# A change to a kernel

A Trainium2 kernel in raw Bass. Each change is traced through the code before it is run; then its result is given, and at the end why.

## The kernel

This version passes the check below. Parts that the changes do not touch are left out, as marked.

~~~python
import concourse.bass as bass
from concourse import mybir
from contextlib import ExitStack
def build_program(nc, x, src, dst, etype, eweight, conv_w, conv_b, lin_w, lin_b, bases, w_comp, out):
    fp32, bf16 = mybir.dt.float32, mybir.dt.bfloat16
    i32, u32 = mybir.dt.int32, mybir.dt.uint32
    ALU = mybir.AluOpType
    ACT = mybir.ActivationFunctionType
    AX = mybir.AxisListType
    ds = bass.ds
    P = 128
    N, D = x.shape
    E = src.shape[0]
    LAYERS = conv_w.shape[0]
    RELS, NB = w_comp.shape
    BLK = 125
    NBLK = N // BLK
    ROWL = E // BLK
    TILES = -(-E // P)
    TPB = 33
    BT = 3
# ... lines 22 to 30 stand in the diff
    PAIRS = DH * DN // 2
    DC = TS + TS % 2
    EC = DC + PAIRS
# ... lines 34 to 40 stand in the diff
    QW = BW * NBLK
    WIN = 256
# ... lines 43 to 46 left out
    NSMP = E // SSTEP // BLK
    GRP = 4
    GN = GRP * BW
    NGRP = -(-(N // BW) // GRP)
    CH = 480
# ... lines 52 to 54 left out
    CW = [CH] * (NCH - 1) + [N - CH * (NCH - 1)]
# ... lines 56 to 60 left out
    WN = 48
    WBACK = 21
    LO = [P * j // TPB - WBACK for j in range(TPB)]
# ... lines 64 to 69 left out
    with ctx:
# ... lines 71 to 74 left out
        ps = ctx.enter_context(nc.psum_tensor("ps", [P, 8, 512], fp32))
        arena = sb("arena", [P, ADJ], bf16)
        hT = sb("hT", [P, N], fp32)
        dinv_all = sb("dinv_all", [P, N], fp32)
# ... lines 79 to 83 left out
        ident = sb("ident", [P, P], fp32)
# ... lines 85 to 96 left out
        def carve(byte, cols, dt, size):
            return arena[:, byte // 2:(byte + cols * size) // 2].bitcast(dt)
# ... lines 99 to 131 left out
        wposf = sb("wposf", [P, PG], fp32)
        wpos = sb("wpos", [P, PG], u32)
# ... lines 134 to 137 left out
                for a in range(2)] for s in range(SLOTS // 2)]
# ... lines 139 to 162 stand in the diff
        aggf = carve(120640, NB * P, fp32, 4).rearrange("p (b n) -> p b n", b=NB)
        aggD = carve(122688, NB * DN, fp32, 4).rearrange("p (b n) -> p b n", b=NB)
# ... lines 165 to 170 left out
        idxg = carve(124448, TPB, u32, 4)
        iota_w = carve(124608, CODES, fp32, 4)
        iota_l = carve(145280, BLK, fp32, 4)
        ystage = carve(125312, 2 * D, fp32, 4).rearrange("p (s d) -> p s d", s=2)
        ystageD = carve(126336, 2 * D, fp32, 4).rearrange("p (s d) -> p s d", s=2)
        gat = carve(127360, TPB * D, fp32, 4).rearrange("p (j d) -> p j d", j=TPB)
# ... lines 177 to 183 stand in the diff
        H4 = 12544
        g_h = [carve(H4 * l, N, fp32, 4) for l in range(LAYERS)]
        g_hs = carve(H4 * 3, N, fp32, 4)
        g_iota = carve(H4 * 4, N, fp32, 4)
        g_hot = carve(H4 * 5, N, fp32, 4)
        G0 = H4 * 6
        g_dst, g_src, g_w, g_ty = [carve(G0 + 3328 * a, TILES, dt, 4) for a, dt in enumerate((fp32, u32, fp32, fp32))]
# ... lines 191 to 250 left out
        s_back = [sem(f"reloaded{r}") for r in range(6)]
# ... lines 252 to 258 left out
        s_x1r = sem("x1_rows_loaded")
# ... lines 260 to 267 left out
        s_wjob = sem("node_windows_transposed")
        s_wev = sem("node_windows_copied")
        s_rel = sem("coefficients_of_layer_done")
        s_abs = sem("distances_ready")
        s_ho = sem("source_onehots_ready")
        s_md = sem("dense_moving_ready")
        s_sb = sem("quad_built")
        s_se = sem("quad_copied")
        s_dp = sem("dense_product_done")
        s_da = sem("dense_sum_copied")
        s_df = sem("dense_transformed")
        s_dv = sem("dense_variance")
        s_dsq = sem("dense_std")
        s_dy = sem("dense_normalised")
        s_dout = sem("dense_stored")
# ... lines 283 to 291 left out
        s_fv = sem("chunk_variance")
        s_fs = sem("chunk_std")
        s_y = sem("chunk_normalised")
        s_out = sem("chunk_stored")
# ... lines 296 to 325 left out
        def cover(j):
            need = min(N, (j + 1) * UBT * BLK)
# ... lines 328 to 333 stand in the diff
        GC = UBT * BLK
        GW = [min(N, GC * (c + 1)) - GC * c for c in range(NUB)]
        PASSES = 1 + LAYERS + NB
        def general_sp(sp):
# ... lines 338 to 342 left out
            sp.dma_start(g_bases[:, :, :], bases.rearrange("b i o -> i b o")).then_inc(e_ld, 16)
            sp.dma_start(g_linb[:, :], lin_b.rearrange("(o d) -> o d", o=1).broadcast_to([P, D])).then_inc(e_ld, 16)
# ... lines 345 to 353 left out
        def general_pool(pool):
            pool.wait_ge(s_x1d, 16 * NUB)
            nc.gpsimd.iota(g_iota[:, :], pattern=[[1, N]], base=0, channel_multiplier=0, allow_small_or_imprecise_dtypes=True).then_inc(e_io, 1)
# ... lines 357 to 371 left out
        def general_act(act):
            act.wait_ge(e_mm, TILES + 1)
            for c in range(NUB):
                ins = nc.scalar.activation(dinv_all[:, GC * c:GC * c + GW[c]], ps[:, c, 0:GW[c]], ACT.Sqrt, bias=onesf[:, 0:1])
# ... lines 376 to 395 left out
            def onehots(p):
                with dve.Fori(0, TILES) as t:
                    dve.wait_ge(e_mm, t + ((TILES + 1) * p + 1))
                    if p > 0:
                        V.tensor_copy(g_idx1[:, 0:1], g_src[:, ds(t, 1)]).then_inc(e_idx, 1)
                    if p <= LAYERS:
                        V.tensor_scalar(g_hot[:, :], g_iota[:, :], g_dst[:, ds(t, 1)], None, ALU.is_equal).then_inc(e_hot, 1)
                    else:
                        co = g_coef[:, ds(t, 1), p - 1 - LAYERS]
                        V.tensor_scalar(g_hot[:, :], g_iota[:, :], g_dst[:, ds(t, 1)], co, ALU.is_equal, ALU.mult).then_inc(e_hot, 1)
                dve.wait_ge(e_mm, (TILES + 1) * (p + 1))
# ... lines 407 to 463 left out
        def general_pe(pe):
# ... lines 465 to 508 left out
            for b in range(NB):
# ... lines 510 to 514 left out
                for j in range(NUB):
                    pe.wait_ge(e_lc, NUB * (1 + b) + j)
                    for q, s in enumerate(blocks_of(j)):
                        last = T.matmul(ps[0:BLK, 7, D * q:D * (q + 1)], g_hs[:, BLK * s:BLK * (s + 1)], g_bases[:, b, :], start=True, stop=True)
                    last.then_inc(e_lin, 1)
        @block.sync
        def _(sp):
# ... lines 522 to 532 left out
            sp.dma_start(compB[:, :], w_comp.rearrange("(o r) b -> o (r b)", o=1).broadcast_to([P, RELS * NB])).then_inc(s_wl, 16)
# ... lines 534 to 542 left out
            with nc.allow_non_contiguous_dma(reason="a column per row block"):
                sp.dma_start(dinv_col[0:BLK, :], dinv_d[0:N].rearrange("(s p) -> p s", p=BLK)).then_inc(s_dinvl, 16)
            sp.dma_start(dinv_all[:, :], dinv_d[0:N].rearrange("(o n) -> o n", o=1).broadcast_to([P, N])).then_inc(s_dinva, 16)
# ... lines 546 to 553 left out
            sp.dma_start(h_old[0], hT[:, :]).then_inc(s_hs, 16)
            A0 = NCH * (LAYERS - 1)
# ... lines 556 to 572 stand in the diff
                sp.dma_start(x1_d[b0 * BLK:b1 * BLK, :].rearrange("(s p) d -> p s d", p=BLK), xb[0:BLK, b0:b1, :]).then_inc(s_x1d, 16)
            FULL = P * (NCHK - 1)
            out_v = out[0:FULL, :].rearrange("(s p) d -> s p d", p=P)
            sp.wait_ge(s_flag, 1)
            covered = sp.value_load(flag[0:1, 0:1], min_val=0, max_val=1)
            with sp.If(covered == 1):
                sp.wait_ge(s_x1d, 16 * NUB)
# ... lines 580 to 595 stand in the diff
                sp.wait_ge(s_dout, 16 * DH)
# ... lines 597 to 674 left out
        def _(act):
# ... lines 676 to 695 left out
            for a in range(2):
                for q in range(3):
# ... lines 698 to 700 left out
                    for bb in range(nb):
                        ins = nc.scalar.copy(o[:, bb, :, :], ps[:, n % 7, 256 * bb:256 * bb + 256].rearrange("p (h g) -> p h g", h=2))
# ... lines 703 to 711 left out
            def write_block(c, i, slot):
# ... lines 713 to 715 left out
                at = i * (2 * GN) + slot * GN
                nc.scalar.copy(region[:, :, at:at + GN], ps[:, 3 + k % SLOTS, 0:GN * NBLK].rearrange("p (n s) -> p s n", s=NBLK), saturate=False).then_inc(s_ach, 1)
                counts = ps[:, 3 + k % SLOTS, 0:GN * NBLK]
                nc.scalar.activation(above[k % SLOTS], counts, ACT.Relu, bias=minus7[:, 0:1], accum_out=over[:, k:k + 1]).then_inc(s_adj, 1)
            def parts(l, t):
                if t < NUB:
                    b0, nb = blocks_of(t)[0], len(blocks_of(t))
                    act.wait_ge(s_uf, NUB * l + t + 1)
                    nc.scalar.copy(u[0:BLK, b0:b0 + nb, 0, :], work[0:BLK, t % 3, 0:nb * D].rearrange("p (s d) -> p s d", d=D)).then_inc(s_hi, 1)
                if 0 < t <= NUB:
                    b0, nb = blocks_of(t - 1)[0], len(blocks_of(t - 1))
                    act.wait_ge(s_r1, NUB * l + t)
                    nc.scalar.copy(u[0:BLK, b0:b0 + nb, 1, :], work[0:BLK, (t - 1) % 3, 0:nb * D].rearrange("p (s d) -> p s d", d=D)).then_inc(s_mid, 1)
# ... lines 729 to 747 left out
            for l in range(1, LAYERS):
                for t in range(NUB + 1):
                    parts(l, t)
# ... lines 751 to 757 stand in the diff
                if j < NUB:
                    b0, nb = blocks_of(j)[0], len(blocks_of(j))
                    act.wait_ge(s_var, j + 1)
                    nc.scalar.activation(rstd[0:BLK, b0:b0 + nb], mv[0:BLK, b0:b0 + nb, 1], ACT.Sqrt, bias=epst[0:BLK, 0:1]).then_inc(s_std, 1)
                if j > 0:
                    b0, nb = blocks_of(j - 1)[0], len(blocks_of(j - 1))
                    act.wait_ge(s_shift, j)
                    for q in range(b0, b0 + nb):
                        ins = nc.scalar.activation(xb[0:BLK, q, :], xb[0:BLK, q, :], ACT.Identity, bias=shift[0:BLK, q:q + 1], scale=rstd[0:BLK, q:q + 1])
                        ins.then_inc(s_x1, 1) if q == b0 + nb - 1 else ins.then_inc(s_ach, 1)
            act.wait_ge(s_flag, 1)
            covered = act.value_load(flag[0:1, 0:1], min_val=0, max_val=1)
            with act.If(covered == 1):
                act.wait_ge(s_zero, 4)
# ... lines 772 to 790 stand in the diff
                        else:
                            ins.then_inc(s_ach, 1)
                def root(c):
                    act.wait_ge(s_fv, c + 1)
                    nc.scalar.activation(fst[:, 8:9], fst[:, 7:8], ACT.Sqrt, bias=epst[:, 0:1]).then_inc(s_fs, 1)
                def root_dense(h):
                    act.wait_ge(s_dv, h + 1)
                    nc.scalar.activation(fstD[0:DN, 8:9], fstD[0:DN, 7:8], ACT.Sqrt, bias=epst[0:DN, 0:1]).then_inc(s_dsq, 1)
# ... lines 799 to 828 stand in the diff
                root_dense(DH - 1)
                root(NCHK - 1)
# ... lines 831 to 833 left out
        def _(dve):
            chain = [0]
            def link(ins):
                chain[0] = chain[0] + 1
                ins.then_inc(s_vch, 1)
                dve.wait_ge(s_vch, chain[0])
            def rolled(lo, hi, links, body):
                start = chain[0]
                with dve.Fori(lo, hi) as i:
                    chain[0] = (i - lo) * links + start
                    body(i)
                chain[0] = start + links * (hi - lo)
# ... lines 846 to 907 left out
            def onehots(k, pair, first, groups=2):
                if not first:
                    dve.wait_ge(s_blk, k - (SLOTS - 2))
                for a in range(2):
                    w = (P, QW)[a]
                    codes = sT[a][:, ds(k * 8, 8 * groups)].rearrange("p (j t) -> p j t", t=2)
                    V.tensor_tensor(hot[pair][a][:, 0:GRP * groups, 0:w, :], iota_v[:, None, 0:w, :].broadcast_to([P, GRP * groups, w, 2]),
                                    codes[:, :, None, :].broadcast_to([P, GRP * groups, w, 2]), ALU.is_equal).then_inc(s_hot, 1)
            def scaled(l, t):
# ... lines 917 to 920 left out
                bank = BANK0[t] if l == 0 else 5 + t % 3
# ... lines 922 to 941 left out
            def post(l, c):
                w, at = CW[c], CH * c
# ... lines 944 to 947 left out
                V.tensor_tensor(z, ps[:, agg_bank(l, c), 0:w], dinv_all[:, at:at + w], ALU.mult).then_inc(s_rd, 1)
                dve.wait_ge(s_rd, 2 * NCH * l + 2 * c + 1)
                V.tensor_scalar(m, z, b, 0.0, ALU.add, ALU.min).then_inc(s_rd, 1)
                dve.wait_ge(s_rd, 2 * NCH * l + 2 * c + 2)
                link(V.tensor_scalar(z, z, b, 0.0, ALU.add, ALU.max))
                link(V.tensor_tensor(h, h, z, ALU.add))
                dve.wait_ge(s_exp, NCH * l + c + 1)
# ... lines 955 to 967 stand in the diff
                        ins = V.scalar_tensor_tensor(cb, relw, s, cb, ALU.mult, ALU.add)
                    if r == RELS - 1 and b == NB - 1:
                        ins.then_inc(s_rel, 1)
                        dve.wait_ge(s_rel, 2 if dense else 1)
                    else:
                        link(ins)
            def windows():
                dve.wait_ge(s_wev, 4)
                dve.wait_ge(s_nid, 1)
                link(V.tensor_tensor(dstD[:, :], dstD[:, :], nodeD[:, :], ALU.subtract))
                link(V.tensor_scalar(insD[:, :], dstD[:, :], 0.0, None, ALU.is_ge))
                link(V.scalar_tensor_tensor(insD[:, :], dstD[:, :], 2.0, insD[:, :], ALU.is_lt, ALU.mult, accum_out=totals[:, 3:4]))
                link(V.tensor_tensor(wE[:, DC:EC], wE[:, DC:EC], insD[:, :], ALU.mult))
                link(V.tensor_scalar(srcHi[:, :], nloD[:, :], 0.5, 1.0 / BLK, ALU.add, ALU.mult))
# ... lines 982 to 988 stand in the diff
                if i == 1:
# ... lines 990 to 1015 left out
            dve.wait_ge(s_back[1], 48)
# ... lines 1017 to 1024 left out
            for c in range(NCH):
                post(L, c)
                if c == 0:
                    windows()
                    V.tensor_scalar(totals[:, 2:3], excess[:, :], 0.0, float(E) / P, ALU.is_equal, ALU.mult).then_inc(s_tot, 1)
                if c == 3:
                    dve.wait_ge(s_totp, 1)
                    link(V.tensor_scalar(flagf[0:1, 0:3], ps[0:1, 7, 0:3], float(E), None, ALU.is_equal))
# ... lines 1033 to 1043 stand in the diff
                    b0, nb = blocks_of(t)[0], len(blocks_of(t))
                    dve.wait_ge(s_lin, t + 1)
                    y = xb[0:BLK, b0:b0 + nb, :]
                    link(V.tensor_tensor(y, ps[0:BLK, 5 + t % 3, 0:nb * D].rearrange("p (s d) -> p s d", d=D), y, ALU.add))
                    for q in range(nb):
                        link(V.bn_stats(bnst[0:BLK, q, 0:6], xb[0:BLK, b0 + q, :]))
                    for q in range(nb):
                        ins = V.bn_aggr(mv[0:BLK, b0 + q, :], bnst[0:BLK, q, 0:6])
                        ins.then_inc(s_var, 1) if q == nb - 1 else link(ins)
                    dve.wait_ge(s_var, t + 1)
                if t > 0:
                    b0, nb = blocks_of(t - 1)[0], len(blocks_of(t - 1))
                    dve.wait_ge(s_std, t)
                    link(V.reciprocal(rstd[0:BLK, b0:b0 + nb], rstd[0:BLK, b0:b0 + nb]))
# ... lines 1058 to 1064 stand in the diff
            with dve.If(covered == 1):
                def indices(c, g, count=TPB):
                    a, w = GB[g], min(count, GB[g + 1]) - GB[g]
                    if w > 0:
                        V.tensor_copy(idxg[:, a:a + w], srcI[:, ds(c * TPB + a, w)]).then_inc(s_idx, 1)
# ... lines 1070 to 1072 left out
                def moving(c, q, head, n=BT):
                    if q >= MS:
                        dve.wait_ge(s_mu, c * TB + (q - MS + 1))
                    elif not head and q < TB % MS:
                        dve.wait_ge(s_mu, c * TB - (TB % MS - 1 - q))
# ... lines 1078 to 1094 stand in the diff
                def fold(c, batches=TB):
                    dve.wait_ge(s_mu, c * TB + batches)
                    link(V.tensor_tensor(acc[:, :], ps[:, 0, 0:NB * P], carry[:, :], ALU.add))
                    V.tensor_copy(carry[:, :], ps[:, 1, 0:NB * P]).then_inc(s_fold, 1)
                    dve.wait_ge(s_fold, c + 1)
                def stats(c):
# ... lines 1101 to 1105 left out
                    V.bn_aggr(fst[:, 6:8], fst[:, 0:6]).then_inc(s_fv, 1)
                def stats_dense(h):
                    dve.wait_ge(s_df, h + 1)
                    yv = ystageD[0:DN, 1, :]
                    link(V.tensor_tensor(yv, ps[0:DN, 3, 0:D], x1rD[0:DN, ds(h, 1), :].rearrange("p s d -> p (s d)"), ALU.add))
                    link(V.bn_stats(fstD[0:DN, 0:6], yv))
                    V.memset(fstD[0:DN, 10:11], 0.0)
                    V.bn_aggr(fstD[0:DN, 6:8], fstD[0:DN, 0:6]).then_inc(s_dv, 1)
                def norm_dense(h, first):
                    dve.wait_ge(s_dsq, h + 1)
                    link(V.reciprocal(fstD[0:DN, 9:10], fstD[0:DN, 8:9]))
                    if not first:
                        dve.wait_ge(s_dout, h * 16)
                    V.tensor_scalar(ystageD[0:DN, 0, :], ystageD[0:DN, 1, :], fstD[0:DN, 6:7], fstD[0:DN, 9:10], ALU.subtract, ALU.mult).then_inc(s_dy, 1)
                    dve.wait_ge(s_dy, h + 1)
                def norm(c, first):
                    dve.wait_ge(s_fs, c + 1)
                    link(V.reciprocal(fst[:, 9:10], fst[:, 8:9]))
                    if not first:
                        dve.wait_ge(s_out, c * 16)
# ... lines 1126 to 1164 stand in the diff
                norm_dense(DH - 1, False)
                stats(NCHK - 1)
                norm(NCHK - 1, False)
# ... lines 1168 to 1171 left out
        def _(pe):
            T = nc.tensor
            pe.wait_ge(s_const, 6)
            pe.wait_ge(s_cmp, NSMP)
            for b in range(UB):
                for k in range(NSMP):
                    last = T.matmul(ps[:, 7, b:b + 1], cmp[0:BLK, k, P * b:P * (b + 1)], ones[0:BLK, 0:1], start=(k == 0), stop=(k == NSMP - 1))
            last.then_inc(s_cnt, 1)
            n = 0
            def job(parts):
# ... lines 1182 to 1184 left out
                for o0, o1, src_ap, rows in parts:
                    last = T.transpose(ps[0:src_ap.shape[1], n % 7, o0:o1], src_ap, ident[0:rows, 0:rows])
                last.then_inc(s_job, 1)
# ... lines 1188 to 1234 left out
            def rows(l, c, s, first=False, end=False):
                for k in range(3):
                    last = one_row(l, c, s, k, first, end)
                return last
            def own_loops(l, c):
                lo, end = CH * c, CH * c + CW[c]
                while lo < end:
# ... lines 1242 to 1246 left out
                    lo = hi
# ... lines 1248 to 1276 left out
            for s in range(NBLK - 1):
# ... lines 1278 to 1283 stand in the diff
                for j in range(NUB):
                    pe.wait_ge(s_h, l * NCH + (cover(j) - NCH))
                    if j >= 3:
                        pe.wait_ge(s_uf, NUB * l + j - 2)
# ... lines 1288 to 1303 stand in the diff
                    for s in range(NBLK - 1):
                        if c == 0 and s % UBT == 0:
                            pe.wait_ge(s_u, NUB * l + s // UBT + 1)
                        rows(l, c, s, first=(s == 0))
# ... lines 1308 to 1310 left out
                    rows(l, c, NBLK - 1, end=True).then_inc(s_agg, 1)
# ... lines 1312 to 1318 stand in the diff
                    pe.wait_ge(s_var, j - 2)
                for q, s in enumerate(blocks_of(j)):
                    for k in range(LAYERS + 1):
                        hk = h_old[k] if k < LAYERS else hT
                        last = T.matmul(ps[0:BLK, 5 + j % 3, D * q:D * (q + 1)], hk[:, BLK * s:BLK * (s + 1)], linT[:, k, :],
                                        start=(k == 0), stop=(k == LAYERS))
                last.then_inc(s_lin, 1)
            pe.wait_ge(s_flag, 1)
            covered = pe.value_load(flag[0:1, 0:1], min_val=0, max_val=1)
            with pe.If(covered == 1):
                pe.wait_ge(s_zero, 4)
                pe.wait_ge(s_x1, NUB)
                def tile(c, j, count):
                    q = j // BT
                    if j % BT == 0:
                        pe.wait_ge(s_g[q], c * (16 * BT) + 16 * min(BT, count - j))
# ... lines 1335 to 1337 left out
                    for bank, a, b in cuts:
                        if a >= b:
                            continue
                        o = ps[:, bank, 0:NB * P].rearrange("p (b n) -> p b n", b=NB)[:, :, a + off[bank]:b + off[bank]]
                        last = T.matmul(o, gat[:, j, :], mov[:, q % MS, j % BT, :, a - LO[j]:b - LO[j]], start=False, stop=False, skip_group_check=True)
# ... lines 1343 to 1352 stand in the diff
                                        movD[:, k % 2, i, :, :].rearrange("p b v -> p (b v)"), start=True, stop=True)
                    last.then_inc(s_sb, 1)
                def dense(s, half):
                    last = T.matmul(ps[:, 5, 0:NB * DN].rearrange("p (b n) -> p b n", b=NB), xb[0:BLK, s, :],
# ... lines 1357 to 1401 stand in the diff
        'L0_gnn_lin_b', 'L1_gnn_bases', 'L1_gnn_w_comp']
# ... lines 1403 to 1421 left out
~~~

## The check

Each version is built for the chip and then run in the instruction-level simulator with its race detector on. The run must end, and the outputs must be finite and agree with the reference within bounds. A version can fail by a data race, a semaphore race, a deadlock, NaN or inf, wrong values, a read of memory that it has not written, or a refusal by the build. The simulator fills memory that was never written with NaN and refuses most reads of bytes that still belong to an earlier tile.

## Change 1, to the kernel above

~~~diff
--- before.py
+++ after.py
@@ -22,9 +22,9 @@
     TB = TPB // BT
     GB = [0, 12, 24, TPB]
     DN = 64
-    DH = 16
+    NCHK = 13
+    DH = 2 * (NCHK - 1)
     SN = N - DN * DH
-    NCHK = -(-SN // P)
     LNODES = SN - P * (NCHK - 1)
     LTILES = -(-(LNODES * TPB) // P) + 6
     TS = TPB * (NCHK - 1) + LTILES
@@ -34,7 +34,8 @@
     QD = 8
     CODES = 2 * NBLK
     PG = PAIRS // P
-    assert NCHK == DH + 1 and DN == 8 * QD and PAIRS == P * PG
+    QC = 2 * QD
+    assert NCHK == -(-SN // P) and DN == 8 * QD and PAIRS == P * PG
     PADN = 4095
     assert N == NBLK * BLK and E == ROWL * BLK and 0 < LNODES <= P
     BW = 5
@@ -139,24 +140,25 @@
         iota_v = uflat[:, 2560:2560 + 2 * P].rearrange("p (v t) -> p v t", t=2)
         over = uflat[:, 2560 + 2 * P:2560 + 2 * P + 2 * NGRP].bitcast(fp32)
         above = [arena[:, 74000 // 2 + 500 * s:74000 // 2 + 500 * (s + 1)] for s in range(SLOTS)]
-        RB = CH * NBLK * 2
-        h_old = [carve(RB * l, N, fp32, 4) for l in range(LAYERS)]
-        basesS = carve(12544, NB * D, fp32, 4).rearrange("p (b d) -> p b d", b=NB)
-        srcI = carve(14592, TS, u32, 4)
-        dl = carve(16800, TS, fp32, 4)
-        hiD = carve(19008, PAIRS, fp32, 4)
-        nloD = carve(21056, PAIRS, fp32, 4)
-        rawD = [carve((48000, 50048, 52096, 56576)[a], PAIRS, dt, 4).rearrange("p (g e) -> p g e", g=PG) for a, dt in enumerate((i32, i32, i32, fp32))]
-        rawDf = [carve((48000, 50048, 52096, 56576)[a], PAIRS, fp32, 4).rearrange("p (g e) -> p g e", g=PG) for a in range(4)]
-        tyE = carve(RB + 12544, EC, fp32, 4)
-        wE = carve(RB + 16800, EC, fp32, 4)
-        linbB = carve(RB + 21056, D, fp32, 4)
-        nodeD = carve(RB + 21568, PAIRS, fp32, 4)
-        dstD = hiD
+        h_old = [carve(at, N, fp32, 4) for at in (0, 18944, 48000)]
+        basesS = carve(94016, NB * D, fp32, 4).rearrange("p (b d) -> p b d", b=NB)
+        srcI = carve(12544, TS, u32, 4)
+        dl = carve(14208, TS, fp32, 4)
+        nloD = carve(15872, PAIRS, fp32, 4)
+        hiD = carve(90880, PAIRS, fp32, 4)
+        RAWD = (48000, 51072, 60544, 63616)
+        rawD = [carve(RAWD[a], PAIRS, dt, 4).rearrange("p (g e) -> p g e", g=PG) for a, dt in enumerate((i32, i32, i32, fp32))]
+        rawDf = [carve(RAWD[a], PAIRS, fp32, 4).rearrange("p (g e) -> p g e", g=PG) for a in range(4)]
+        tyE = carve(31456, EC, fp32, 4)
+        wE = carve(36192, EC, fp32, 4)
+        linbB = carve(40928, D, fp32, 4)
+        nodeD = carve(41440, PAIRS, fp32, 4)
+        dstD = carve(44512, PAIRS, fp32, 4)
         insD = carve(78592, PAIRS, fp32, 4)
-        srcHi = carve(80640, PAIRS, fp32, 4)
-        coef = carve(2 * RB + 12544, NB * EC, fp32, 4).rearrange("p (b t) -> p b t", b=NB)
-        sD = [carve(at, DN * NB * NBLK, fp32, 4).rearrange("p (m n) -> p m n", n=DN) for at in (23104, 78144)]
+        srcHi = carve(81664, PAIRS, fp32, 4)
+        coefS = carve(71840, NB * DC, fp32, 4).rearrange("p (b t) -> p b t", b=NB)
+        coefD = carve(78592, NB * PAIRS, fp32, 4).rearrange("p (b t) -> p b t", b=NB)
+        sD = [carve(at, DN * NB * NBLK, fp32, 4).rearrange("p (m n) -> p m n", n=DN) for at in (18944, 44544)]
         xb = carve(103744, NBLK * D, fp32, 4).rearrange("p (s d) -> p s d", s=NBLK)
         acc = carve(116544, NB * P, fp32, 4)
         carry = carve(118592, NB * P, fp32, 4)
@@ -177,7 +179,7 @@
         zeros = arena[:, 144256 // 2:144256 // 2 + 512]
         x1r = carve(0, NCHK * D, fp32, 4).rearrange("p (s d) -> p s d", s=NCHK)
         x1rD = dinv_all[:, 0:DH * D].rearrange("p (s d) -> p s d", s=DH)
-        hotD = dinv_all[:, DH * D:DH * D + 8 * BLK].rearrange("p (s i v) -> p s i v", s=2, i=4)
+        hotD = carve(96128, 8 * BLK, fp32, 4).rearrange("p (s i v) -> p s i v", s=2, i=4)
         MS = 4
         mov = hT[:, 0:MS * BT * NB * WN].rearrange("p (s i b w) -> p s i b w", s=MS, i=BT, b=NB)
         movD = u[:, :, :, :].rearrange("p s k d -> p (s k d)")[:, 0:2 * 8 * NB * CODES].bitcast(fp32).rearrange("p (s i b w) -> p s i b w", s=2, i=4, b=NB)
@@ -328,6 +330,9 @@
             return -(-need // CH)
         def blocks_of(j):
             return range(UBT * j, min(NBLK, UBT * (j + 1)))
+        def three(a):
+            bank, n = (1, 1, 5, 5)[a], PAIRS // 3
+            return ps[:, bank:bank + 3, n * (a % 2):n * (a % 2) + n]
         def agg_bank(l, c):
             return c % 3 if l == 0 else c % 5
         block = ctx.enter_context(nc.Block())
@@ -556,17 +561,17 @@
             sp.wait_ge(s_edst, 80)
             sp.dma_start(srcI[:, :], edge_d[1][:, 0:TS]).then_inc(s_back[0], 16)
             sp.dma_start(dl[:, :], edge_d[0][:, 0:TS]).then_inc(s_back[0], 16)
-            sp.dma_start(basesS[:, :, :], bases.rearrange("b i o -> i b o")).then_inc(s_back[0], 16)
             sp.dma_start(wE[:, 0:DC], edge_d[3][:, 0:DC]).then_inc(s_back[1], 16)
             sp.dma_start(tyE[:, 0:DC], edge_d[2][:, 0:DC]).then_inc(s_back[1], 16)
             sp.dma_start(linbB[:, :], lin_b.rearrange("(o d) -> o d", o=1).broadcast_to([P, D])).then_inc(s_back[1], 16)
             for l in range(1, LAYERS):
                 sp.wait_ge(s_h, NCH * l)
                 if l == LAYERS - 1:
-                    sp.wait_ge(s_wjob, 4)
+                    sp.wait_ge(s_wjob, 2)
                 sp.dma_start(h_old[l], hT[:, :]).then_inc(s_hs, 16)
             sp.wait_ge(s_agg, A0 + 4)
             sp.dma_start(xb[0:BLK], x.rearrange("(s p) d -> p s d", p=BLK)).then_inc(s_back[4], 16)
+            sp.dma_start(basesS[:, :, :], bases.rearrange("b i o -> i b o")).then_inc(s_back[4], 16)
             for j in range(NUB):
                 b0, b1 = blocks_of(j)[0], blocks_of(j)[-1] + 1
                 sp.wait_ge(s_x1, j + 1)
@@ -580,16 +585,14 @@
                 sp.dma_start(x1r[:, 0:NCHK - 1, :], x1_d[0:FULL, :].rearrange("(s p) d -> p s d", p=P)).then_inc(s_x1r, 16)
                 sp.dma_start(x1r[0:LNODES, NCHK - 1, :], x1_d[FULL:SN, :]).then_inc(s_x1r, 16)
                 sp.dma_start(x1rD[0:DN], x1_d[SN:N, :].rearrange("(s p) d -> p s d", p=DN)).then_inc(s_x1r, 16)
-                sp.wait_ge(s_y, 1)
-                sp.dma_start(out[0:P, :], ystage[:, 0, :]).then_inc(s_out, 16)
                 out_w = out[SN:N, :].rearrange("(s p) d -> s p d", p=DN)
-                with sp.Fori(1, NCHK - 1) as c:
-                    sp.wait_ge(s_dy, c)
-                    sp.dma_start(out_w[ds(c - 1, 1), :, :].rearrange("s p d -> (s p) d"), ystageD[0:DN, 0, :]).then_inc(s_dout, 16)
-                    sp.wait_ge(s_y, c + 1)
-                    sp.dma_start(out_v[ds(c, 1), :, :].rearrange("s p d -> (s p) d"), ystage[:, 0, :]).then_inc(s_out, 16)
-                sp.wait_ge(s_dy, DH)
-                sp.dma_start(out[N - DN:N, :], ystageD[0:DN, 0, :]).then_inc(s_dout, 16)
+                with sp.Fori(1, NCHK) as c:
+                    sp.wait_ge(s_dy, c * 2 - 1)
+                    sp.dma_start(out_w[ds(c * 2 - 2, 1), :, :].rearrange("s p d -> (s p) d"), ystageD[0:DN, 0, :]).then_inc(s_dout, 16)
+                    sp.wait_ge(s_y, c)
+                    sp.dma_start(out_v[ds(c - 1, 1), :, :].rearrange("s p d -> (s p) d"), ystage[:, 0, :]).then_inc(s_out, 16)
+                    sp.wait_ge(s_dy, c * 2)
+                    sp.dma_start(out_w[ds(c * 2 - 1, 1), :, :].rearrange("s p d -> (s p) d"), ystageD[0:DN, 0, :]).then_inc(s_dout, 16)
                 sp.wait_ge(s_y, NCHK)
                 sp.dma_start(out[FULL:SN, :], ystage[0:LNODES, 0, :]).then_inc(s_out, 16)
                 sp.wait_ge(s_out, 16 * NCHK)
@@ -751,7 +754,7 @@
                 if l == LAYERS - 1:
                     for a, o in enumerate((dstD, nloD, tyE[:, DC:EC], wE[:, DC:EC])):
                         act.wait_ge(s_wjob, a + 1)
-                        nc.scalar.copy(o, ps[:, 1 + a, 0:PAIRS]).then_inc(s_wev, 1)
+                        nc.scalar.copy(o.rearrange("p (k n) -> p k n", k=3), three(a)).then_inc(s_wev, 1)
                 for c in range(NCH):
                     exps(l, c)
             for j in range(NUB + 1):
@@ -772,19 +775,19 @@
                 nc.scalar.copy(ps[:, 4, 0:CODES], iota_w[:, :]).then_inc(s_iw, 1)
                 def onehots(c, k):
                     for i in range(4):
-                        ins = nc.scalar.activation(hotD[:, k % 2, i, :], iota_l[:, :], ACT.Abs, bias=nloD[:, ds(c * (4 * QD) + (4 * k + i), 1)])
+                        ins = nc.scalar.activation(hotD[:, k % 2, i, :], iota_l[:, :], ACT.Abs, bias=nloD[:, ds(c * (4 * QC) + (4 * k + i), 1)])
                         if i == 3:
                             ins.then_inc(s_abs, 1)
                         else:
                             ins.then_inc(s_ach, 1)
-                    act.wait_ge(s_abs, c * QD + (k + 1))
+                    act.wait_ge(s_abs, c * QC + (k + 1))
                     hq = hotD[:, k % 2, :, :].rearrange("p i v -> p (i v)")
                     nc.scalar.activation(hq, hq, ACT.Relu, bias=onesf[:, 0:1], scale=-1.0).then_inc(s_ho, 1)
-                def evict(c, k, half):
-                    act.wait_ge(s_sb, c * QD + (k + 1))
+                def evict(c, k):
+                    act.wait_ge(s_sb, c * QC + (k + 1))
                     for w in range(2):
-                        at = 8 * k + 4 * w
-                        o = sD[half][0:BLK, :, at:at + 4].rearrange("p m (n t) -> p m n t", t=2)
+                        at = 8 * (k % QD) + 4 * w
+                        o = sD[k // QD][0:BLK, :, at:at + 4].rearrange("p m (n t) -> p m n t", t=2)
                         ins = nc.scalar.copy(o, ps[0:BLK, 6 + w, 0:2 * NB * CODES].rearrange("p (n m t) -> p m n t", n=2, t=2))
                         if w == 1:
                             ins.then_inc(s_se, 1)
@@ -799,30 +802,30 @@
                 def copy_dense(h):
                     act.wait_ge(s_dp, h + 1)
                     nc.scalar.copy(aggD[:, :, :].rearrange("p b n -> p (b n)"), ps[:, 5, 0:NB * DN]).then_inc(s_da, 1)
-                def chunk(c, rank, half, following=True):
-                    for k in range(QD):
-                        if k == 0 and rank >= 2:
-                            act.wait_ge(s_dp, c - 1)
-                        evict(c, k, half)
-                        if k < QD - 2:
+                def chunk(c, first, following=True):
+                    for k in range(QC):
+                        if k == 0 and not first:
+                            copy_dense(c * 2 - 2)
+                        if k == QD and not first:
+                            copy_dense(c * 2 - 1)
+                        evict(c, k)
+                        if k < QC - 2:
                             onehots(c, k + 2)
                         elif following:
-                            onehots(c + 1, k + 2 - QD)
-                        if k == 0 and rank >= 2:
-                            root_dense(c - 2)
-                        if k == 4 and rank >= 1:
+                            onehots(c + 1, k + 2 - QC)
+                        if k == 3 and not first:
+                            root_dense(c * 2 - 2)
+                        if k == 8 and not first:
                             root(c - 1)
-                        if k == 6 and rank >= 1:
-                            copy_dense(c - 1)
+                        if k == 12 and not first:
+                            root_dense(c * 2 - 1)
                 onehots(0, 0)
                 onehots(0, 1)
-                chunk(0, 0, 0)
-                chunk(1, 1, 1)
-                with act.Fori(1, DH // 2 - 1) as i:
-                    chunk(i * 2, 2, 0)
-                    chunk(i * 2 + 1, 2, 1)
-                chunk(DH - 2, 2, 0)
-                chunk(DH - 1, 2, 1, following=False)
+                chunk(0, True)
+                with act.Fori(1, NCHK - 2) as c:
+                    chunk(c, False)
+                chunk(NCHK - 2, False, following=False)
+                copy_dense(DH - 2)
                 root_dense(DH - 2)
                 root(NCHK - 2)
                 copy_dense(DH - 1)
@@ -955,13 +958,13 @@
                 V.scalar_tensor_tensor(h, m, -1.0, h, ALU.add, ALU.add).then_inc(s_h, 1)
                 dve.wait_ge(s_h, NCH * l + c + 1)
             def relation(r, dense):
-                lo, n, k = (DC, PAIRS, 1) if dense else (0, DC, 2)
-                part = lambda v: v.rearrange("p (k n) -> p k n", k=k)
-                relw = ps[:, 5:5 + k, 0:n // k]
+                lo, n, coef = (DC, PAIRS, coefD) if dense else (0, DC, coefS)
+                part = lambda v: v.rearrange("p (k n) -> p k n", k=2)
+                relw = ps[:, 5:7, 0:n // 2]
                 link(V.scalar_tensor_tensor(relw, part(tyE[:, lo:lo + n]), float(r), part(wE[:, lo:lo + n]), ALU.is_equal, ALU.mult))
                 for b in range(NB):
                     s = compB[:, r * NB + b:r * NB + b + 1]
-                    cb = part(coef[:, b, lo:lo + n])
+                    cb = part(coef[:, b, :])
                     if r == 0:
                         ins = V.tensor_scalar(cb, relw, s, None, ALU.mult)
                     else:
@@ -982,7 +985,6 @@
                 link(V.tensor_scalar(srcHi[:, :], srcHi[:, :], -0.5, MAGIC, ALU.add, ALU.add))
                 link(V.tensor_scalar(srcHi[:, :], srcHi[:, :], MAGIC, None, ALU.subtract))
                 link(V.scalar_tensor_tensor(nloD[:, :], srcHi[:, :], float(BLK), nloD[:, :], ALU.mult, ALU.subtract))
-                link(V.scalar_tensor_tensor(hiD[:, :], srcHi[:, :], 2.0, dstD[:, :], ALU.mult, ALU.add))
                 link(V.tensor_tensor(totals[:, 1:2], totals[:, 1:2], totals[:, 3:4], ALU.add))
             for i in range(GPC // 2):
                 onehots(2 * i, i % 2, i < 2)
@@ -1033,11 +1035,13 @@
                     link(V.tensor_tensor(flagf[0:1, 0:1], flagf[0:1, 0:1], flagf[0:1, 1:2], ALU.mult))
                     link(V.tensor_tensor(flagf[0:1, 0:1], flagf[0:1, 0:1], flagf[0:1, 2:3], ALU.mult))
                     V.tensor_copy(flag[0:1, 0:1], flagf[0:1, 0:1]).then_inc(s_flag, 1)
+                if c == 1:
+                    link(V.scalar_tensor_tensor(hiD[:, :], srcHi[:, :], 2.0, dstD[:, :], ALU.mult, ALU.add))
                 if 1 <= c <= RELS // 2:
                     relation(2 * c - 2, True)
                     relation(2 * c - 1, True)
                 if c == RELS // 2 + 1:
-                    dve.wait_ge(s_back[4], 16)
+                    dve.wait_ge(s_back[4], 32)
                     link(V.tensor_tensor(xb[0:BLK], xb[0:BLK], linbB[0:BLK, None, :].broadcast_to([BLK, NBLK, D]), ALU.add))
             for t in range(NUB + 1):
                 if t < NUB:
@@ -1058,7 +1062,7 @@
                     V.scalar_tensor_tensor(shift[0:BLK, b0:b0 + nb], mv[0:BLK, b0:b0 + nb, 0], -1.0, rstd[0:BLK, b0:b0 + nb],
                                            ALU.mult, ALU.mult).then_inc(s_shift, 1)
             dve.wait_ge(s_x1, NUB)
-            dve.wait_ge(s_back[0], 48)
+            dve.wait_ge(s_back[0], 32)
             before = chain[0]
             dve.wait_ge(s_flag, 1)
             covered = dve.value_load(flag[0:1, 0:1], min_val=0, max_val=1)
@@ -1078,17 +1082,17 @@
                     for i in range(n):
                         ins = V.scalar_tensor_tensor(mov[:, q % MS, i, :, :], ps[:, 4:5, 0:WN].broadcast_to([P, NB, WN]),
                                                      dl[:, ds(c * TPB + (BT * q + i), 1)],
-                                                     coef[:, :, ds(c * TPB + (BT * q + i), 1)].broadcast_to([P, NB, WN]),
+                                                     coefS[:, :, ds(c * TPB + (BT * q + i), 1)].broadcast_to([P, NB, WN]),
                                                      ALU.is_equal, ALU.mult)
                         if i == n - 1:
                             ins.then_inc(s_m, 1)
                 def quad(c, k, head):
                     if not head or k >= 2:
-                        dve.wait_ge(s_sb, c * QD + (k - 1))
+                        dve.wait_ge(s_sb, c * QC + (k - 1))
                     for i in range(4):
                         ins = V.scalar_tensor_tensor(movD[:, k % 2, i, :, :], ps[:, 4:5, 0:CODES].broadcast_to([P, NB, CODES]),
-                                                     hiD[:, ds(c * (4 * QD) + (4 * k + i), 1)],
-                                                     coef[:, :, ds(c * (4 * QD) + (DC + 4 * k + i), 1)].broadcast_to([P, NB, CODES]),
+                                                     hiD[:, ds(c * (4 * QC) + (4 * k + i), 1)],
+                                                     coefD[:, :, ds(c * (4 * QC) + (4 * k + i), 1)].broadcast_to([P, NB, CODES]),
                                                      ALU.is_equal, ALU.mult)
                         if i == 3:
                             ins.then_inc(s_md, 1)
@@ -1126,39 +1130,42 @@
                     V.tensor_scalar(ystage[:, 0, :], ystage[:, 1, :], fst[:, 6:7], fst[:, 9:10], ALU.subtract, ALU.mult).then_inc(s_y, 1)
                     dve.wait_ge(s_y, c + 1)
                 def chunk(c, rank, count=TPB, following=TPB):
-                    at_stats, at_norm = (7, 9) if count == TPB else (6, 6)
+                    full = count == TPB
                     for q in range(-(-count // BT)):
+                        if q == 0 and full:
+                            quad(c, 0, rank == 0)
                         moving(c, q, rank == 0, min(BT, count - BT * q))
-                        if count == TPB:
-                            for k in range(QD):
-                                if (4 * k + 3) // BT == q:
-                                    quad(c, k, rank == 0)
                         if q == 0 and rank >= 1:
                             indices(c, 1, count)
-                        if q == 1 and rank >= 1:
                             fold(c - 1)
                             indices(c, 2, count)
-                        if q == 2 and rank >= 2:
-                            stats_dense(c - 2)
+                        if full:
+                            for k in range(1, QC):
+                                if (2 * k - 1) // BT == q:
+                                    quad(c, k, rank == 0)
                         if q == 3 and rank >= 1:
+                            stats_dense(c * 2 - 2)
+                        if q == 4 and rank >= 1:
                             dve.wait_ge(s_mu, c * TB + 2)
                             V.tensor_tensor(aggf[:, :, :].rearrange("p b n -> p (b n)"), ps[:, 2, 0:NB * P], acc[:, :], ALU.add).then_inc(s_af, 1)
-                        if q == 5 and rank >= 2:
-                            norm_dense(c - 2, rank == 2)
-                        if q == at_stats and rank >= 1:
-                            if rank == 1:
-                                dve.wait_ge(s_x1r, 48)
+                        if q == 5 and rank >= 1:
+                            norm_dense(c * 2 - 2, rank == 1)
+                        if q == 6 and rank >= 1:
                             stats(c - 1)
-                        if q == at_norm and rank >= 1:
+                        if q == (8 if full else 6) and rank >= 1:
                             norm(c - 1, rank == 1)
                         if q == 7:
                             indices(c + 1, 0, following)
+                        if q == 9 and rank >= 1:
+                            stats_dense(c * 2 - 1)
+                        if q == 10 and rank >= 1:
+                            norm_dense(c * 2 - 1, False)
                 chunk(0, 0)
+                dve.wait_ge(s_x1r, 48)
                 chunk(1, 1)
-                chunk(2, 2)
-                rolled(3, NCHK - 2, 7, lambda c: chunk(c, 3))
-                chunk(NCHK - 2, 3, following=LTILES)
-                chunk(NCHK - 1, 3, count=LTILES, following=0)
+                rolled(2, NCHK - 2, 10, lambda c: chunk(c, 2))
+                chunk(NCHK - 2, 2, following=LTILES)
+                chunk(NCHK - 1, 2, count=LTILES, following=0)
                 fold(NCHK - 1, -(-LTILES // BT))
                 V.tensor_copy(aggf[:, :, :].rearrange("p b n -> p (b n)"), acc[:, :]).then_inc(s_af, 1)
                 stats_dense(DH - 1)
@@ -1278,6 +1285,11 @@
                 rows(0, NCH - 1, s, first=(s == 0))
             own_loops(0, NCH - 1)
             rows(0, NCH - 1, NBLK - 1, end=True).then_inc(s_agg, 1)
+            def node_windows(turn):
+                for a in (2 * turn, 2 * turn + 1):
+                    for g in range(PG):
+                        last = T.transpose(three(a)[:, g // 2, P * (g % 2):P * (g % 2) + P], rawDf[a][:, g, :], ident[:, :])
+                    last.then_inc(s_wjob, 1)
             for l in range(1, LAYERS):
                 if l > 1:
                     pe.wait_ge(s_rel, l - 1)
@@ -1288,16 +1300,15 @@
                     products(l, j)
                 if l == LAYERS - 1:
                     pe.wait_ge(s_wflt, 3)
-                    for a in range(4):
-                        for g in range(PG):
-                            last = T.transpose(ps[:, 1 + a, P * g:P * (g + 1)], rawDf[a][:, g, :], ident[:, :])
-                        last.then_inc(s_wjob, 1)
+                    node_windows(0)
                 for c in range(NCH):
                     if l == LAYERS - 1 and c == 1:
-                        pe.wait_ge(s_wev, 4)
+                        node_windows(1)
+                        pe.wait_ge(s_wev, 2)
                     if c >= 5:
                         pe.wait_ge(s_rd, 2 * NCH * l + 2 * (c - 5) + 1)
                     if l == LAYERS - 1 and c == 3:
+                        pe.wait_ge(s_wev, 4)
                         pe.wait_ge(s_tot, 3)
                         pe.wait_ge(s_dl, 1)
                         T.matmul(ps[0:1, 7, 0:3], onesf[:, 0:1], totals[:, 0:3], start=True, stop=True).then_inc(s_totp, 1)
@@ -1312,7 +1323,8 @@
             pe.wait_ge(s_flag, 1)
             pe.wait_ge(s_rel, LAYERS - 1)
             pe.wait_ge(s_hs, 16 * LAYERS + 16)
-            pe.wait_ge(s_back[0], 48)
+            pe.wait_ge(s_back[0], 32)
+            pe.wait_ge(s_back[4], 32)
             for j in range(NUB):
                 pe.wait_ge(s_h, NCH * (LAYERS - 1) + cover(j))
                 if j >= 3:
@@ -1343,10 +1355,10 @@
                     if j % BT == BT - 1 or j == count - 1:
                         last.then_inc(s_mu, 1)
                 def quad(c, k, head):
-                    pe.wait_ge(s_ho, c * QD + (k + 1))
-                    pe.wait_ge(s_md, c * QD + (k + 1))
+                    pe.wait_ge(s_ho, c * QC + (k + 1))
+                    pe.wait_ge(s_md, c * QC + (k + 1))
                     if not head or k >= 1:
-                        pe.wait_ge(s_se, c * QD + k)
+                        pe.wait_ge(s_se, c * QC + k)
                     for i in range(4):
                         at = NB * CODES * (i % 2)
                         last = T.matmul(ps[0:BLK, 6 + i // 2, at:at + NB * CODES], hotD[:, k % 2, i, :],
@@ -1357,45 +1369,64 @@
                                     sD[half][0:BLK].rearrange("p (b v) n -> p b v n", b=NB)[:, :, s, :], start=(s == 0), stop=(s == NBLK - 1))
                     if s == NBLK - 1:
                         last.then_inc(s_dp, 1)
-                def finish(c, rank):
+                def finish(c):
                     pe.wait_ge(s_af, c + 1)
-                    if rank >= 2:
-                        pe.wait_ge(s_dv, c)
                     for b in range(NB):
                         last = T.matmul(ps[:, 3, 0:D], aggf[:, b, :], basesS[:, b, :], start=(b == 0), stop=(b == NB - 1))
                     last.then_inc(s_fin, 1)
                 def finish_dense(h):
                     pe.wait_ge(s_da, h + 1)
-                    pe.wait_ge(s_fv, h + 1)
                     for b in range(NB):
                         last = T.matmul(ps[0:DN, 3, 0:D], aggD[:, b, :], basesS[:, b, :], start=(b == 0), stop=(b == NB - 1))
                     last.then_inc(s_df, 1)
-                def chunk(c, rank, half, count=TPB):
+                def chunk(c, rank, count=TPB):
+                    full = count == TPB
+                    if full:
+                        quad(c, 0, rank == 0)
                     if rank >= 1:
+                        pe.wait_ge(s_se, c * QC)
+                        pe.wait_ge(s_da, c * 2 - 1)
+                        for s in range(4):
+                            dense(s, 1)
                         pe.wait_ge(s_fold, c)
                     for bank in (2, 0, 1):
                         T.matmul(ps[:, bank, 0:NB * P], zeros[:, 0:P], zeros[:, 0:NB * P], start=True, stop=False, skip_group_check=True)
                     for j in range(count):
                         tile(c, j, count)
                         if rank >= 1:
-                            if j == 4:
-                                pe.wait_ge(s_se, c * QD)
-                            for s in ((j - 4,) if count == TPB else (2 * j - 8, 2 * j - 7)):
+                            if j == 1:
+                                if rank >= 2:
+                                    pe.wait_ge(s_dv, c * 2 - 2)
+                                finish_dense(c * 2 - 2)
+                            for s in (2 * j, 2 * j + 1):
+                                if 4 <= s < NBLK:
+                                    dense(s, 1)
+                            if j == 13:
+                                pe.wait_ge(s_dv, c * 2 - 1)
+                                finish(c - 1)
+                            if j == 20:
+                                pe.wait_ge(s_fv, c)
+                                finish_dense(c * 2 - 1)
+                        if full:
+                            if j % 2 == 1 and j < 2 * QC - 1:
+                                quad(c, (j + 1) // 2, rank == 0)
+                            if j == 16:
+                                pe.wait_ge(s_se, c * QC + QD)
+                                if rank >= 1:
+                                    pe.wait_ge(s_da, c * 2)
+                            for s in (2 * j - 32, 2 * j - 31):
                                 if 0 <= s < NBLK:
-                                    dense(s, 1 - half)
-                        if count == TPB and j % 4 == 3 and j // 4 < QD:
-                            quad(c, j // 4, rank == 0)
-                        if j == 14 and rank >= 1:
-                            finish(c - 1, rank)
-                    if rank >= 1:
-                        finish_dense(c - 1)
-                chunk(0, 0, 0)
-                chunk(1, 1, 1)
-                with pe.Fori(1, DH // 2) as i:
-                    chunk(i * 2, 2, 0)
-                    chunk(i * 2 + 1, 2, 1)
-                chunk(NCHK - 1, 2, 0, LTILES)
-                finish(NCHK - 1, 2)
+                                    dense(s, 0)
+                    if not full:
+                        pe.wait_ge(s_fv, c)
+                        finish_dense(c * 2 - 1)
+                chunk(0, 0)
+                chunk(1, 1)
+                with pe.Fori(2, NCHK - 1) as c:
+                    chunk(c, 2)
+                chunk(NCHK - 1, 2, LTILES)
+                pe.wait_ge(s_dv, DH)
+                finish(NCHK - 1)
             with pe.Else():
                 general_pe(pe)
 _INS = ['x', 'src', 'dst', 'edge_type_8', 'edge_weight', 'L0_gnn_conv_w', 'L0_gnn_conv_b', 'L0_gnn_lin_w',
~~~

### Trace

1. The hunks, in order.
- Constants: `NCHK = 13`, `DH = 24` (was 16), `QC = 16`; `SN`, `LNODES`, `TS`, `PAIRS`, `DC`, `EC` follow.
- Arena: `h_old`, `basesS`, `srcI`, `dl`, `nloD`, `hiD`, `rawD`, `tyE`, `wE`, `nodeD`, `dstD`, `srcHi`, `sD`, `hotD` move; `coef` splits into `coefS`, `coefD`.
- `three(a)`: PSUM banks 1-3 or 5-7.
- SP: `basesS` moves to `s_back[4]`; wait `s_wjob` 2; new store loop.
- ACT: window copies from `three(a)`; `chunk` over 16 quads.
- DVE: `relation` with `k=2` on banks 5-6; `hiD` moves to `c == 1`; `s_back` counts; `chunk` reordered.
- PE: `node_windows` in two turns; `finish`, `finish_dense`, `chunk` rewritten.

2. Sizes. `N` is not printed. `g_h` pitch 12544 and `xb` at 103744 to 116544 (12800 B = NBLK·128·4) give NBLK = 25, N = 3125, D = 128. New values: SN = 3125 − 1536 = 1589, ⌈1589/128⌉ = 13, LNODES = 53, LTILES = 14 + 6 = 20, TS = 416, PAIRS = 768, PG = 6, DC = 416, EC = 1184. The assert holds. NB = 4 (`acc` is 2048 B), CODES = 50, NCH = 7, LAYERS = 3.

3. Arena bytes. `srcI` 12544-14208, `dl` to 15872, `nloD` to 18944, `h_old[1]` 18944-31444, `tyE` 31456-36192, `wE` to 40928, `linbB` to 41440, `nodeD` to 44512, `dstD` to 47584, `h_old[2]` 48000-60500. `coefS` 71840-78496, `coefD` 78592-90880, `hiD` to 93952, `basesS` 94016-96064, `hotD` 96128-100128. `sD` is 25600 B each: 18944-44544 and 44544-70144. These ranges tile cleanly.

4. `h_old[2]` covers `rawD[0]` (48000) and `rawD[1]` (51072-54144); `rawD[2]` starts at 60544. Is the DMA into `h_old[2]` after the reads? `sp.wait_ge(s_wjob, 2)` follows the transposes of a = 0, 1, the two it overlaps. Closed by that wait.

5. `coefD` covers `insD` and `srcHi` (81664-84736, that is `coefD[:, 1, :]`). In the `c == 1` trip the linked `hiD` instruction reads `srcHi` and stands before `relation(0, True)`, so `link` orders the read ahead of the overwrite. Why `hiD` must wait for `c == 1` depends on the adjacency readers and on `post`'s waits, which are left out. The same holds for `basesS` behind `s_agg, A0 + 4`.

6. `three(a)`, n = 256. a = 0: banks 1-3, columns 0-255; a = 1: same banks, 256-511; a = 2, 3: banks 5-7. Transposes g = 0..5 write bank g//2, 128 columns each; the copy reads (k, n) in the same order.

7. Does PE write a bank while ACT reads it? PE issues a = 0, increments `s_wjob` to 1, and issues the six transposes of a = 1 with no wait in `node_windows`. ACT runs `act.wait_ge(s_wjob, a + 1)`, so with a = 0 it passes at 1 and copies `ps[:, 1:4, 0:256]` on all 128 partitions, while PE writes `ps[:, 1:4, 256:512]`. Nothing holds PE until `s_wev` reaches 1, and nothing holds ACT until `s_wjob` reaches 2. The Trainium skill, page "PSUM — Partial Sum Buffer", states that two engines on one bank and quadrant collide even at disjoint columns, and that guards go by bank, not by address. The replaced code gave each a its own bank `1 + a`. The lines directly above the ACT loop are left out; the printed wait is the only order visible. Turn 1 repeats the pattern on banks 5-7: ACT reads a = 2 at `s_wjob` 3 while PE writes a = 3. This is an unordered pair on every schedule: a bank conflict.

8. Turn 1 has a further neighbour. `three(2)` and `three(3)` use banks 5-7, which `products` fills and `scaled` reads (`5 + t % 3`). `node_windows(1)` stands after the c = 0 rows, which wait `s_u` up to the last block group; what raises `s_u` is left out, so that order is not settled here. `relation(.., True)` writes banks 5-6 after `windows()` waited `s_wev, 4`. The bank 7 matmul at c = 3 now has `pe.wait_ge(s_wev, 4)`; rows of c = 1 on bank 1 follow `s_wev, 2`. Both close.

9. `relation`: dense n//2 = 384 ≤ 512, sparse 208; fp32 PSUM write, one PSUM input per instruction. Legal.

10. `s_back` counts: `[0]` has two DMAs, 32; `[4]` has two, 32, and both waiters ask for 32. No partial wait is printed.

11. Main loop counts. PE quads per full chunk: k = 0, then odd j = 1..29 give k = 1..15: 16. DVE: (2k−1)//3 runs 0..9 for k = 1..15, inside q = 0..10. Links per rolled trip: `fold` 1, two `stats_dense` 4, two `norm_dense` 2, `norm` 1, total 8, plus `stats`. The old 7 = 1 + 2 + 1 + 1 + stats gives stats = 2, so 10 matches. ACT chunks 0..11; copies h = 0..21 inside, 22 and 23 after.

12. Deadlock test, chunk c = 1. PE `quad(1,0)` needs `s_md` 17 (DVE q = 0, first action) and `s_se` 16. It then waits `s_da` 1: `copy_dense(0)` needs `s_dp` 1, raised at chunk 0, j = 28 (s = 24). ACT evicts (1,0) next. `dense(s,1)` ends at j = 12, `s_dp` 2; ACT `copy_dense(1)` at k = 8 precedes `evict(1,8)` and PE's j = 16 wait on `s_da` 2 is met. `finish_dense(0)` at j = 1 feeds `stats_dense(0)` at q = 3; `finish(0)` at j = 13 waits `s_dv` 1 and `s_af` from q = 4, which needs `s_mu` 13 (tile 5). `stats(0)` at q = 6, `finish_dense(1)` at j = 20 waits `s_fv` 1; tile 18 needs `moving` q = 6, issued before `stats`. `root(0)` after k = 8 needs `s_fv` 1, reachable since DVE quads to k = 9 need `s_sb` c·16 + 8 only. No cycle appears.

13. Reuse. `sD[0]` rewritten by `evict(c,0)` after `s_dp` 2c − 1; `sD[1]` by `evict(c,8)` after `s_dp` 2c. `aggD` rewritten by `copy_dense(2c−1)`, whose `s_dp` matmul follows `finish_dense(2c−2)` in PE program order. `copy_dense(2c)` follows `finish_dense(2c−1)` at j = 20 likewise (`s_dp` at j = 28). Bank 3 alternates under `s_dv`, `s_fv`. Last chunk, count 20: j = 20 never comes, the tail `finish_dense(23)` covers it; ACT order copy 22, root_dense 22, root 11, copy 23 fits. SP waits dy 2c−1, y c, dy 2c match the DVE order q = 5, 8, 10; `s_dout` reaches 16·24.

14. Weighing. Build, counts and the main loop close. The one fault found is step 7: PE transposes into banks 1-3 (then 5-7) unordered against ACT's reads of the same banks, met in the last layer before the main loop. The bytes are disjoint, so the outcome depends on the detector guarding by bank, as the hardware rule demands; the values would otherwise be right. Forecast: a data race, as a PSUM bank conflict.

Verdict before the run: it fails with a data race (chance of passing: 22 in 100).

### Result

The version failed with a data race.

~~~text
PsumBankConflict: PSUM bank conflict (core 0): Activation READ(ps) and the earlier PE WRITE(ps) both use PSUM bank 1, partitions 0-31, and nothing orders them: the earlier instruction is PE instruction #2680 and engine Activation is only synchronized with PE instructions through #2678.
Prior Instruction I-9851 :  PE Matmult out=[dt.float32@ps_set+896:[[4096, 128], [1, 128]]] in=[dt.float32@ident_set:[[128, 128], [1, 128]], dt.float32@arena_set+12896:[[39250, 128], [1, 128]]] start_tensor_calc=True stop_tensor_calc=True is_transpose=True tile_size=(128, 128) tile_position=(0, 0) 
Current Instruction I-1466 : ACT TensorCopy wait:S[node_windows_transposed]>=1 out=[dt.float32@arena_set+11128:[[39250, 128], [1, 768]]] in=[dt.float32@ps_set+512:[[4096, 128], [512, 3], [1, 256]]]  update:S[node_windows_copied]++1
~~~

## Trying a fix

Step 7 of the trace found this fault. The PE output at `ps_set+896` is bank 1, column 384: `a` = 1, `g` = 1. The Activation read at `ps_set+512` is `three(0)`, released by `node_windows_transposed` >= 1. Both turns share the one wait `a + 1`, so that line needs the turn's full count.

~~~diff
--- before.py
+++ after.py
@@ -754,5 +754,5 @@
                 if l == LAYERS - 1:
                     for a, o in enumerate((dstD, nloD, tyE[:, DC:EC], wE[:, DC:EC])):
-                        act.wait_ge(s_wjob, a + 1)
+                        act.wait_ge(s_wjob, 2 * (a // 2) + 2)
                         nc.scalar.copy(o.rearrange("p (k n) -> p k n", k=3), three(a)).then_inc(s_wev, 1)
                 for c in range(NCH):
~~~

Activation now waits for 2, 2, 4, 4, so it reads banks 1-3 or 5-7 only after both jobs of that turn. PE issues `node_windows(1)` before it waits on `s_wev`, and its c = 0 rows use bank 0, so no wait cycle arises. No count changes. The risk left is a second fault hidden behind this one, in the moved arena ranges or in the reordered main loop, whose printed waits close on recount. Chance of passing: 77 in 100.

The patched version passed the check.

The pass confirms that waiting for both windows of a turn orders the bank reads; the patched version was not run on a chip. This cures the fault on banks 1-3 and, by the same line, on banks 5-7. It gives up only the overlap, within a turn, of the first window's copy with the second window's transposes, which was the fault itself. The three-bank packing and the rest of the change stay.

## Why change 1 failed

The deciding rule is in the Trainium skill, page "PSUM — Partial Sum Buffer": two engines must be kept apart per bank and quadrant, even when they touch disjoint columns. The wait `a + 1` was safe before the change because each `a` owned bank `1 + a`. A chip would be harmed whenever the accesses overlap in time: the page reports a collision error and wrong reads (not run).

The trace in hindsight. Step 7 decided it, with the real cause; its second case, banks 5-7, is absent from the patched version, where those copies wait for 4.

Step 3, "These ranges tile cleanly", is false: `sD[0]` (18944-44544) overlies `h_old[1]`, `tyE`, `wE`, `linbB`, `nodeD` and the first 32 bytes of `dstD`; `sD[1]` (44544-70144) overlies the rest of `dstD` and `h_old[2]`.

Step 12, "quads to k = 9 need `s_sb` c·16 + 8 only", is false: 19 // 3 = 6 puts k = 10 before `stats`, needing c·16 + 9; still no cycle.

Step 7, "The lines directly above the ACT loop are left out", is false of the copy loop over `a`: the `parts(l, t)` loop is printed there. The finding stands.

Steps 5 and 8 rested on left-out lines; the patched version keeps that code and passed, which settles those doubts for the simulator only. The message settles step 14's doubt: the detector guards by bank.

To carry over. When a change packs several TensorE outputs into different columns of one PSUM bank, check that another engine's read is ordered against every one of those writes in that bank and quadrant, not only against the write of its own columns. Either the read waits for the write to complete, or the write waits for the read to complete.
